# A change to a kernel

A Trainium2 kernel in raw Bass. Each change is traced through the code before it is run; then its result is given, and at the end why.

## The inputs

From the reference program:

~~~python
kernel_name = 'mk_hybrid_d1_jaxref_r8_c8f875'
~~~

The reference program's inputs, by name, type and shape:

~~~text
L0_attn_a_query: float32 [4, 256, 256]
L0_attn_a_w_q: float32 [256, 2048]
L0_attn_a_b_q: float32 [2048]
L0_attn_a_w_k: float32 [256, 2048]
L0_attn_a_b_k: float32 [2048]
L0_attn_a_w_v: float32 [256, 2048]
L0_attn_a_b_v: float32 [2048]
L0_attn_a_w_o: float32 [2048, 256]
L0_attn_a_b_o: float32 [256]
L0_attn_b_Wq: float32 [2048, 256]
L0_attn_b_Wk: float32 [2048, 256]
L0_attn_b_Wv: float32 [2048, 256]
L0_attn_b_Wg: float32 [2048, 256]
L0_attn_b_Wo: float32 [256, 2048]
L0_attn_b_Ws1: float32 [16, 256]
L0_attn_b_Ws2: float32 [1024, 16]
L0_attn_b_bs2: float32 [1024]
L0_attn_b_g_norm_weight: float32 [128]
L0_ffn_weight: int8 [256, 256]
L0_ffn_w_scale: float32 [256, 1]
L0_ffn_bias: float32 [256]
~~~

## The kernel

This version passes the check below. Parts that the changes do not touch are left out, as marked.

~~~python
from contextlib import ExitStack
import concourse.bass as bass
from concourse import mybir
F32 = mybir.dt.float32
F32R = mybir.dt.float32r
BF16 = mybir.dt.bfloat16
F16 = mybir.dt.float16
I8 = mybir.dt.int8
ALU = mybir.AluOpType
ACT = mybir.ActivationFunctionType
AX = mybir.AxisListType
P = 128
B, T, D = 4, 256, 256
HEADS = 16
PAIRS = HEADS // 2
TILES = B * T // P
C = D // P
HALF = B * T // 2
HT = TILES // 2
# ... lines 20 to 26 stand in the diff
RMS_EPS = 1e-5
QUANT_EPS = 1e-7
CLAMP = 32.0
ROUND = 12582912.0
K_ID, K_ZERO, K_NEG, K_TRI, K_COS, K_SIN, K_QCOS, K_QSIN, K_END = 0, 128, 256, 384, 768, 1024, 1280, 1536, 1792
A_TASKS = ["q0", "q1", "k0", "k1", "v0", "v1", "v2", "v3"]
B_TASKS = ["s", "q0", "q1", "z", "k0", "k1", "c0", "c1", "c2", "et", "c3"]
B_FILLS = [[0, 1, 2, 3, 4, 5], [6, 7, None, 8, 9, 10]]
NA, NB = len(A_TASKS), len(B_TASKS)
def layer_kernel(nc, x_in, a_wq, a_bq, a_wk, a_bk, a_wv, a_bv, a_wo, a_bo,
                 b_wq, b_wk, b_wv, b_wg, b_wo, b_ws1, b_ws2, b_bs2, b_gw,
                 f_w, f_ws, f_bias, consts, out):
    with ExitStack() as ctx:
        def sb(name, shape, dt=F32):
            return ctx.enter_context(nc.sbuf_tensor(name, shape, dt))
        def sem(name):
            return ctx.enter_context(nc.semaphore(name))
        ps = ctx.enter_context(nc.psum_tensor("ps", [P, 8, 512], F32))
        PJ = [ps[:, 0, :], ps[:, 1, :]]
        W_ = [ps[:, 2, :], ps[:, 3, :]]
        X_ = [ps[:, 4, :], ps[:, 5, :]]
        O_ = ps[:, 6, :]
        Y_ = ps[:, 7, :]
        const = sb("const", [P, K_END])
        ident = const[:, K_ID:K_ID + P]
        tri3 = const[:, K_TRI:K_TRI + 384]
# ... lines 53 to 65 stand in the diff
        wo = sb("wo", [P, 2, D])
        wos = sb("wos", [P, 2, D])
        qT = sb("qT", [P, 2, B * T])
        kT = sb("kT", [P, 2, B * T])
# ... lines 70 to 79 left out
        accT = sb("accT", [P, C, B * T])
        bv_b = sb("bv_b", [P, HD])
        bo_b = sb("bo_b", [P, D])
        bq = sb("bq", [P, HEADS])
        bqs = sb("bqs", [P, HEADS])
        bk = sb("bk", [P, HEADS])
        negmax = sb("negmax", [P, 2, 2])
# ... lines 87 to 94 stand in the diff
        es_lo = sb("es_lo", [P, HALF], F32R)
        sums = sb("sums", [P, 2 * P], F32R)
# ... lines 97 to 102 stand in the diff
        ok = sb("ok", [P, 2, 2, M])
        okmax = sb("okmax", [P, 4])
        oke = sb("oke", [P, 2, 2, M])
        oksum = sb("oksum", [P, 4])
        okinv = sb("okinv", [P, 4])
        qp = sb("qp", [P, 2, 2 * M])
        z0 = sb("z0", [P, 2, T])
        og = sb("og", [P, 4 * P])
        osq = wv[:, :, :].rearrange("p c n -> p (c n)")
# ... lines 112 to 127 left out
        qbT = sb("qbT", [P, C, B * T], BF16)
        w8 = sb("w8", [P, C, D // 4], mybir.dt.int32)
        w8b = sb("w8b", [P, C, D], BF16)
# ... lines 131 to 134 left out
        x_ld = [sem("x_ld%d" % b) for b in range(B)]
        const_ld = sem("const_ld")
        table_ld = sem("table_ld")
        bias_ld = sem("bias_ld")
        small_ld = sem("small_ld")
        cast_done = sem("cast_done")
# ... lines 141 to 147 stand in the diff
                self.stats, self.mv, self.eps, self.rstd, self.xn = (
                    sem(n + x) for x in ("stats", "mv", "eps", "rstd", "xn"))
        class Transposed:
            def __init__(self, n):
                self.tr_ps, self.hi, self.lo = (sem(n + x) for x in ("tr_ps", "hi", "lo"))
        class Ffn:
            def __init__(self, n, banks):
                self.amax, self.sc, self.rs, self.qm, self.qb, self.tr, self.qT, self.ps, self.y, self.y16, self.acc = (
                    sem(n + x) for x in ("amax", "sc", "rs", "qm", "qb", "tr", "qT", "ps", "y", "y16", "acc"))
                self.banks = banks
        norms = [Norm("ln%d_" % k) for k in range(4)]
        xts = [Transposed("xt%d_" % m) for m in range(2)]
# ... lines 160 to 167 stand in the diff
                self.score_ps, self.o_ps, self.y_ps, self.y_acc = (sem(n + x) for x in ("score_ps", "o_ps", "y_ps", "y_acc"))
                self.oT = sem(n + "oT")
                self.o_hi, self.o_lo, self.wo_hi, self.wo_lo = (sem(n + x) for x in ("o_hi", "o_lo", "wo_hi", "wo_lo"))
        a, b_ = Phase("a_"), Phase("b_")
        a_masked, a_max, a_exp, a_rinv, a_norm, a_pt_ps, a_pt = (sem("a_" + n) for n in ("masked", "max", "exp", "rinv", "norm", "pt_ps", "pt"))
        (b_es, b_es_hi, b_es_lo, b_sums, b_rotmul, b_rotcos, b_recip_done, b_rope, b_sc, b_okps, b_okn, b_okmax, b_oksub, b_okexp, b_oksum, b_okinv, b_qp1,
         b_qp, b_qt_ps, b_z, b_w2_ps, b_w2, b_oss, b_oms, b_orms, b_og0, b_og, b_ogt_ps, b_gt,
         b_wos) = (sem("b_" + n) for n in (
# ... lines 176 to 189 left out
        def _(sp):
            xv = x_in.rearrange("(n p) d -> p n d", p=P)
            sp.dma_start(acc[:, 0:2, :], xv[:, 0:2, :]).then_inc(x_ld[0], 16)
            sp.dma_start(const[:, 0:K_TRI], consts[:, 0:K_TRI]).then_inc(const_ld, 16)
            def load_qk(ph, wq_d, wk_d, cols):
                sp.dma_start(w_raw[:, 0, :, :], wq_d.rearrange("(c p) n -> p c n", p=P)[:, :, cols]).then_inc(ph.wqk_ld, 16)
                sp.dma_start(w_raw[:, 1, :, :], wk_d.rearrange("(c p) n -> p c n", p=P)[:, :, cols]).then_inc(ph.wqk_ld, 16)
            def load_v(cols):
                sp.dma_start(wv[:, :, :], a_wv.rearrange("(c p) n -> p c n", p=P)[:, :, cols]).then_inc(a.wv_ld, 16)
            def load_vg(cols):
                for o, w_d in ((0, b_wv), (2 * P, b_wg)):
                    sp.dma_start(wc[:, :, o:o + 2 * P], w_d.rearrange("(c p) n -> p c n", p=P)[:, :, cols]
                                 ).then_inc(b_.wv_ld, 16)
            def load_o(ph, wo_d, rows):
                sp.dma_start(wo[:, :, :], wo_d[rows, :].rearrange("(h p) n -> p h n", p=P)).then_inc(ph.wo_ld, 16)
            pair0 = slice(0, 2 * P)
            sp.dma_start(acc[:, 2:4, :], xv[:, 2:4, :]).then_inc(x_ld[1], 16)
            load_qk(a, a_wq, a_wk, pair0)
            for b in (2, 3):
                sp.dma_start(acc[:, 2 * b:2 * b + 2, :], xv[:, 2 * b:2 * b + 2, :]).then_inc(x_ld[b], 16)
            sp.dma_start(bq[:, :], a_bq).then_inc(bias_ld, 16)
            sp.dma_start(bk[:, :], a_bk).then_inc(bias_ld, 16)
            sp.dma_start(bv_b[:, :], a_bv.rearrange("(o n) -> o n", o=1).to_broadcast([P, HD])).then_inc(bias_ld, 16)
            sp.dma_start(bo_b[:, :], a_bo.rearrange("(o n) -> o n", o=1).to_broadcast([P, D])).then_inc(bias_ld, 16)
            load_v(pair0)
            load_o(a, a_wo, pair0)
            sp.dma_start(w8[:, :, :], f_w.rearrange("(c p) n -> p c n", p=P)).then_inc(small_ld, 16)
            sp.dma_start(ws_b[:, :], f_ws.rearrange("n o -> o n").to_broadcast([P, D])).then_inc(small_ld, 16)
# ... lines 218 to 232 stand in the diff
            sp.wait_ge(a.w_lo, a.splits * PAIRS)
            load_qk(b_, b_wq, b_wk, pair0)
            load_vg(pair0)
            sp.wait_ge(a.y_ps, B * PAIRS + 1)
            load_o(b_, b_wo, pair0)
            with sp.Fori(1, PAIRS) as i:
                cols = bass.ds(i * (2 * P), 2 * P)
                sp.wait_ge(b_.w_lo, b_.splits * i)
                load_qk(b_, b_wq, b_wk, cols)
                load_vg(cols)
                sp.wait_ge(b_.wo_hi, i)
                load_o(b_, b_wo, cols)
            ov = out.rearrange("(n p) d -> p n d", p=P)
            for b in range(B):
                sp.wait_ge(ffns[1].acc, b + 1)
                sp.dma_start(ov[:, 2 * b:2 * b + 2, :], acc[:, 2 * b:2 * b + 2, :]).then_inc(out_st, 16)
            sp.wait_ge(out_st, 16 * B)
        @block.gpsimd
# ... lines 251 to 260 stand in the diff
                g.tensor_scalar(var8[:, two], mv[:, two, 1], LN_EPS, None, ALU.add).then_inc(n.eps, 1)
                pool.wait_ge(n.eps, b + 1)
# ... lines 263 to 269 stand in the diff
                g.tensor_tensor(wo_lo[:, :, :], raw[:, :, :], wo_hi[:, :, :].bitcast(F32), ALU.subtract).then_inc(ph.wo_lo, 1)
            def ffn_add(f, b):
                two = slice(2 * b, 2 * b + 2)
                pool.wait_ge(ffns[f].y16, b + 1)
                g.tensor_tensor(acc[:, two, :], acc[:, two, :], y16[:, 2 * (b % 2):2 * (b % 2) + 2, :], ALU.add).then_inc(ffns[f].acc, 1)
            pool.wait_ge(init_done, 1)
            for b in range(B):
                ln_rsqrt(0, b)
# ... lines 278 to 283 stand in the diff
                return g.memset(accT[:, :, :], 0.0)
            g.memset(oT_hi[:, 1, :, :].bitcast(F32), 0.0)
            g.memset(oT_lo[:, 1, :, :].bitcast(F32), 0.0)
            zero_outputs()
            pool.wait_ge(norms[0].xn, TILES)
# ... lines 289 to 298 stand in the diff
            split_tail(b_, 0, 1)
            ln_rsqrt(1, 2)
            ffn_add(0, 0)
            ln_rsqrt(2, 0)
# ... lines 303 to 305 left out
            split_tail(b_, 0, 2)
            pool.wait_ge(a.y_acc, y_count(B - 1))
            zero_outputs().then_inc(b_.y_acc, 1)
            def rope_mul(n, m, k):
# ... lines 310 to 312 left out
                g.tensor_tensor(ap, ap, const[:, col:col + T].unsqueeze(1).to_broadcast([P, 2, T]), ALU.mult
                                ).then_inc(b_rotmul, 1)
            def exp_tail(phase, half):
                pool.wait_ge(b_es_hi, phase + 1)
                g.tensor_tensor(es_lo[:, :].rearrange("p (t m) -> p t m", t=HT), es[:, HT * half:HT * half + HT, :],
                                es_hi[:, :].bitcast(F32).rearrange("p (t m) -> p t m", t=HT), ALU.subtract).then_inc(b_es_lo, 1)
            def rms(x):
                pool.wait_ge(b_oss, x + 1)
                g.tensor_tensor(oms[:, :], oss[:, :], eps4[:, :], ALU.add).then_inc(b_oms, 1)
# ... lines 322 to 327 left out
            def b_body(i, last):
                x = i * B
                for b in range(B):
# ... lines 331 to 351 left out
                    if b == 2 and not last:
                        split_tail(b_, i + 1, 2)
# ... lines 354 to 357 left out
                    if b == 1 and not last:
                        split_tail(b_, i + 1, 1)
# ... lines 360 to 375 left out
            ffn_add(1, 2)
        @block.scalar
        def _(act):
            s = nc.scalar
# ... lines 380 to 392 stand in the diff
                s.activation(qbT[:, :, b * T:(b + 1) * T],
                             ps[:, ffns[f].banks[b], 0:D].bitcast(BF16).rearrange("p (c t) -> p c t", c=C), ACT.Copy
# ... lines 395 to 401 stand in the diff
            transposed(0, 1, 3)
            act.wait_ge(bias_ld, 16 * 4)
            s.activation(bqs[:, :], bq[:, :], ACT.Copy, scale=SCALE).then_inc(cast_done, 1)
            act.wait_ge(cast_done, 2)
            def a_qk(n, name, pair, half):
                bank, count, done = n
                m, h = "qk".index(name[0]), int(name[1])
                act.wait_ge(a.proj_ps, done)
                dst = (qT, kT)[m][:, h, half * HALF:(half + 1) * HALF]
                bias = (bqs, bk)[m][:, bass.ds(pair * 2 + h, 1)]
                s.activation(dst, PJ[bank], ACT.Identity, bias=bias, scale=(SCALE, 1.0)[m]).then_inc(a.proj_evac[bank], 1)
            def a_exp_step(x):
                for h in range(2):
                    act.wait_ge(a_max, 2 * x + h + 1)
                    for r, (lo, hi) in enumerate(((0, P), (P, 3 * P))):
                        last = s.activation(wt[:, h, lo:hi], wt[:, h, lo:hi], ACT.Exp, bias=negmax[:, h, r:r + 1],
                                            scale=(1.0, -1.0)[r], accum_out=rowsum[:, h, r:r + 1])
                    last.then_inc(a_exp, 1)
            def a_body(i, last):
                x = i * B
                for b in range(B):
                    rest = not (last and b >= 2)
                    half, pair = 1 - b // 2, i + b // 2
                    def fill(f):
                        k = 4 * b + f
                        if rest and b % 2 == 0:
                            bank, before = task(NA, i, k)
                            a_qk((bank, before, 2 * NA * i + NA + k + 1), A_TASKS[f], pair, half)
                    for h in range(2):
# ... lines 431 to 436 stand in the diff
                    if not (last and b == B - 1):
                        a_exp_step(x + b + 1)
                    act.wait_ge(a.o_ps, x + b + 1)
                    src = O_.rearrange("p (h t) -> p h t", h=2)
                    if last:
                        s.activation(oT, src, ACT.Copy).then_inc(a.oT, 1)
                    else:
                        s.activation(oT_hi[:, b // 2, :, (b % 2) * T:(b % 2 + 1) * T], src, ACT.Copy).then_inc(a.o_hi, 1)
                    if last and b == 2:
                        act.wait_ge(a.proj_ps, 2 * NA * PAIRS)
                        split_head(b_, 0, 0)
                        split_head(b_, 0, 1)
                    if last and b == 3:
                        split_head(b_, 0, 2)
# ... lines 451 to 454 left out
                    if b == 0 and not last:
                        for m in range(2):
                            act.wait_ge(a.proj_ps, 2 * NA * i + NA + 2 * m + 2)
                            split_head(a, i + 1, m)
            for f in range(4):
                a_qk((f % 2, f // 2, f + 1), A_TASKS[f], 0, 0)
# ... lines 461 to 468 stand in the diff
                a_body(i, False)
            a_body(PAIRS - 1, True)
            act.wait_ge(table_ld, 16)
# ... lines 472 to 477 stand in the diff
            def b_task(n, name, j, half, phase, recips=None):
                bank, count, done = n
                tl = slice(HT * half, HT * (half + 1))
                if name == "s":
                    act.wait_ge(b_.proj_evac[bank], count + 1)
                    s.activation(es[:, tl, :], clip.rearrange("p (t m) -> p t m", t=HT), ACT.Exp).then_inc(b_es, 1)
                    act.wait_ge(b_es, phase + 1)
                    s.activation(es_hi[:, :].rearrange("p (t m) -> p t m", t=HT), es[:, tl, :], ACT.Copy).then_inc(b_es_hi, 1)
                elif name[0] in "qk":
                    k = int(name[1])
                    act.wait_ge(b_.proj_ps, done)
                    if j >= 0:
                        act.wait_ge(b_rope, j)
                    s.activation(rot[:, k, :], PJ[bank], ACT.Copy)
                    s.activation(rot_s[0:M, k, :], PJ[bank][M:P, :], ACT.Copy)
                    s.activation(rot_s[M:P, k, :], PJ[bank][0:M, :], ACT.Copy).then_inc(b_.proj_evac[bank], 1)
                elif name == "z":
                    act.wait_ge(b_.proj_ps, done)
                    if recips is not None:
                        act.wait_ge(b_recip_done, recips)
                    s.activation(zs[:, :], PJ[bank], ACT.Copy).then_inc(b_.proj_evac[bank], 1)
                elif name == "et":
                    act.wait_ge(b_.proj_ps, done)
                    s.activation(esT[:, half * HALF:(half + 1) * HALF], PJ[bank], ACT.Copy).then_inc(b_.proj_evac[bank], 1)
                elif name[0] == "c":
                    k = int(name[1])
                    act.wait_ge(b_.proj_ps, done)
                    s.activation(v[:, HT * half + k, :], PJ[bank][:, 0:2 * P], ACT.Copy)
                    s.activation(gt[:, k % 2, :], PJ[bank][:, 2 * P:4 * P], ACT.Tanh, scale=0.5).then_inc(b_gt, 1)
# ... lines 507 to 509 left out
            def b_body(i, last):
                x = i * B
                for b in range(B):
# ... lines 513 to 531 left out
                    if b == 0:
                        act.wait_ge(b_.wo_ld, i * 16 + 16)
                        s.activation(wos[:, :, :], wo[:, :, :], ACT.Copy, scale=gwh[:, 0:1]).then_inc(b_wos, 1)
                    if b == 2 and not last:
                        act.wait_ge(b_.proj_ps, 2 * NB * i + 2 * NB)
# ... lines 537 to 540 left out
                    if b == 1 and not last:
                        s.activation(wo_hi[:, :, :], wo[:, :, :], ACT.Copy, scale=gwh[:, 0:1]).then_inc(b_.wo_hi, 1)
                    t(1 if first else 7)
                    if b == 1 and not last:
                        act.wait_ge(b_.proj_ps, 2 * NB * i + NB + 6)
                        split_head(b_, i + 1, 0)
# ... lines 547 to 549 left out
                    for k in range(4):
                        cols = slice(k * P, (k + 1) * P)
                        ins = s.activation(osq[:, cols], O_[:, cols], ACT.Square, scale=float(P) ** -0.5,
                                           accum_out=oss[:, k:k + 1])
                    ins.then_inc(b_oss, 1)
                    if b == 1 and not last:
                        split_head(b_, i + 1, 1)
# ... lines 557 to 562 left out
                    src = X_[1].rearrange("p (h t) -> p h t", h=2)
                    if last:
                        s.activation(oT, src, ACT.Copy).then_inc(b_.oT, 1)
                    else:
                        s.activation(oT_hi[:, b // 2, :, (b % 2) * T:(b % 2 + 1) * T], src, ACT.Copy).then_inc(b_.o_hi, 1)
                    if not (last and b == B - 1):
                        b_okexp_step(x + b + 1)
                    if not first:
                        t(9)
                    if first:
# ... lines 573 to 579 stand in the diff
                b_task((j % 2, j // 2, j + 1), name, rr, 0, 0)
                if name == "s":
                    ffn_copy(0, 3)
                if name == "c0":
                    transposed(1, 2, ffns[0].banks[2])
                if name == "c1":
                    transposed(1, 3, ffns[0].banks[3])
# ... lines 587 to 597 left out
        def _(dve):
# ... lines 599 to 607 left out
            def ln_scale(k, b):
                dve.wait_ge(norms[k].rstd, b + 1)
                for t in (2 * b, 2 * b + 1):
                    d.tensor_scalar(xn[:, t, :], acc[:, t, :], mv[:, t, 0:1], rstd[:, t:t + 1],
                                    ALU.subtract, ALU.mult).then_inc(norms[k].xn, 1)
            def tail(m, b, bank):
                cols = slice(b * T, (b + 1) * T)
                dve.wait_ge(xts[m].hi, b + 1)
                d.tensor_tensor(xT_lo[:, :, cols], ps[:, bank, :].rearrange("p (c t) -> p c t", c=C),
                                xT_hi[:, :, cols].bitcast(F32), ALU.subtract).then_inc(xts[m].lo, 1)
            def ffn_quant(f, b):
# ... lines 619 to 628 left out
                for t in (2 * b, 2 * b + 1):
                    d.tensor_scalar(qm[:, t % 2, :], xn[:, t, :], qrs[:, t:t + 1], ROUND, ALU.mult, ALU.add).then_inc(F.qm, 1)
# ... lines 631 to 633 left out
                d.tensor_scalar(qb[:, 2 * (b % 2):2 * (b % 2) + 2, :], qm[:, :, :], ROUND, None, ALU.subtract).then_inc(F.qb, 1)
            def ffn_out(f, b):
                F = ffns[f]
                dve.wait_ge(F.ps, b + 1)
                if b >= 1:
                    dve.wait_ge(F.y16, b)
                for t in (2 * b, 2 * b + 1):
                    ins = d.scalar_tensor_tensor(out=y32[:, t % 2, :], in0=ps[:, F.banks[b], (t % 2) * D:(t % 2 + 1) * D],
# ... lines 642 to 646 left out
                d.tensor_tensor(y16[:, 2 * (b % 2):2 * (b % 2) + 2, :], y32[:, :, :], fb_b[:, :].unsqueeze(1).to_broadcast([P, 2, D]),
                                ALU.add).then_inc(F.y16, 1)
# ... lines 649 to 652 left out
            for b in range(2, B):
                ln_stats(0, b, x_ld[b], 16)
            for b in range(B):
                tail(0, b, 2 + b)
# ... lines 657 to 664 stand in the diff
                d.tensor_tensor(v[:, HT * half + f, :], PJ[bank][:, 0:2 * P], bv_b[:, bass.ds(pair * (2 * P), 2 * P)],
                                ALU.add).then_inc(a.proj_evac[bank], 1)
            def a_max_step(x):
                for h in range(2):
                    dve.wait_ge(a.score_ps, 2 * x + h + 1)
                    d.tensor_tensor(wt[:, h, 0:P], W_[h][:, 0:P], const[:, K_NEG:K_NEG + P], ALU.add).then_inc(a_masked, 1)
                    d.tensor_tensor_reduce(wt[:, h, P:3 * P], W_[h][:, P:3 * P], const[:, K_ZERO:K_ZERO + 2 * P], -1.0, 3e38,
                                           ALU.add, ALU.min, negmax[:, h, 1:2])
                    dve.wait_ge(a_masked, 2 * x + h + 1)
                    d.tensor_reduce(negmax[:, h, 0:1], wt[:, h, 0:P], AX.X, ALU.max, negate=True).then_inc(a_max, 1)
            def a_norm_step(x):
# ... lines 676 to 678 left out
                for h in range(2):
                    dve.wait_ge(a_rinv, 2 * x + h + 1)
                    for r, (lo, hi) in enumerate(((0, P), (P, 3 * P))):
                        ins = d.tensor_scalar(wt[:, h, lo:hi], wt[:, h, lo:hi], rinv[:, h, r:r + 1], None, ALU.mult)
                    ins.then_inc(a_norm, 1)
            def out_tail(ph, x, b, bank):
                half, cols = b // 2, slice((b % 2) * T, (b % 2 + 1) * T)
                dve.wait_ge(ph.o_hi, x + 1)
                d.tensor_tensor(oT_lo[:, half, :, cols], bank.rearrange("p (h t) -> p h t", h=2),
                                oT_hi[:, half, :, cols].bitcast(F32), ALU.subtract).then_inc(ph.o_lo, 1)
            def add_group(ph, x, b):
                c, half = group(b)
                cols = slice(half * HALF, (half + 1) * HALF)
                dve.wait_ge(ph.y_ps, x + 1)
                d.tensor_tensor(accT[:, c, cols], Y_, accT[:, c, cols], ALU.add).then_inc(ph.y_acc, 1)
            def add_y(ph, x, b):
                dve.wait_ge(ph.y_ps, x + 2)
                d.tensor_tensor(acc[:, 2 * b:2 * b + 2, :], Y_.rearrange("p (t n) -> p t n", t=2),
                                acc[:, 2 * b:2 * b + 2, :], ALU.add).then_inc(ph.y_acc, 1)
            def a_body(i, last):
                x = i * B
                for b in range(B):
                    rest = not (last and b >= 2)
                    half, pair = 1 - b // 2, i + b // 2
# ... lines 703 to 736 left out
                    if last and b == 3:
                        ln_stats(2, 0, ffns[0].acc, 1)
                        ffn_out(0, 1)
            a_max_step(0)
            dve.wait_ge(bias_ld, 16 * 4)
            for f in range(4):
                n = 4 + f
# ... lines 744 to 749 stand in the diff
            ln_stats(1, 3, a.y_acc, y_count(3))
            ln_stats(2, 1, ffns[0].acc, 2)
            ln_scale(2, 0)
            ln_scale(2, 1)
            ln_scale(1, 2)
# ... lines 755 to 760 stand in the diff
                dve.wait_ge(b_.proj_evac[n[0]], n[1] + 1)
                col = (K_QCOS, K_COS)[m]
                ap = rot[:, k, :].rearrange("p (b t) -> p b t", b=2)
                d.tensor_tensor(ap, ap, const[:, col:col + T].unsqueeze(1).to_broadcast([P, 2, T]), ALU.mult
                                ).then_inc(b_rotcos, 1)
            def b_rope_add(r1, k, m, half):
                dve.wait_ge(b_rotcos, r1)
                dve.wait_ge(b_rotmul, r1)
                d.tensor_tensor((qT, kT)[m][:, k, half * HALF:(half + 1) * HALF], rot[:, k, :], rot_s[:, k, :],
                                ALU.add).then_inc(b_rope, 1)
            def b_clip_s(n, phase):
                bank, before, done = n
                dve.wait_ge(b_.proj_ps, done)
                d.tensor_scalar(clip, PJ[bank], -CLAMP, CLAMP, ALU.max, ALU.min).then_inc(b_.proj_evac[bank], 1)
            def b_recip(n, half, k):
                if n is not None:
                    dve.wait_ge(b_.proj_evac[n[0]], n[1] + 1)
                d.reciprocal(enz[:, HT * half + k, :], zs[:, k * P:(k + 1) * P]).then_inc(b_recip_done, 1)
            def b_gate(n, phase, k, half):
                dve.wait_ge(b_gt, HT * phase + k + 1)
                d.scalar_tensor_tensor(out=G[:, HT * half + k, :], in0=gt[:, k % 2, :], scalar=1.0,
                                       in1=PJ[n[0]][:, 2 * P:4 * P], op0=ALU.add, op1=ALU.mult
                                       ).then_inc(b_.proj_evac[n[0]], 1)
            def b_mask(dst, src, ready, count, done):
                dve.wait_ge(ready, count)
                d.tensor_tensor(dst, src[:, 0:384], tri3, ALU.mult).then_inc(done, 1)
# ... lines 787 to 789 left out
            def b_okn_max(x, b, phase):
                dve.wait_ge(b_recip_done, HT * phase + 2 * (b % 2) + 2)
# ... lines 792 to 800 left out
                d.tensor_tensor(oke[:, :, :, :].rearrange("p t h m -> p (t h) m"), ok[:, :, :, :].rearrange("p t h m -> p (t h) m"),
                                okmax[:, :].unsqueeze(2).to_broadcast([P, 4, M]), ALU.add).then_inc(b_oksub, 1)
            def b_slots(x):
# ... lines 804 to 811 left out
                d.tensor_tensor(ap, ap, okinv[:, :].unsqueeze(2).to_broadcast([P, 4, M]), ALU.mult).then_inc(b_qp, 1)
            def b_body(i, last):
                x = i * B
                for b in range(B):
# ... lines 816 to 862 left out
                    d.tensor_tensor(og[:, :].rearrange("p (a n) -> p a n", a=4), og[:, :].rearrange("p (a n) -> p a n", a=4),
                                    orms[:, :].unsqueeze(2).to_broadcast([P, 4, P]), ALU.mult).then_inc(b_og, 1)
# ... lines 865 to 898 left out
            ln_stats(2, 2, ffns[0].acc, 3)
            b_rope_add(2, 1, 0, 0)
            ln_stats(2, 3, ffns[0].acc, 4)
# ... lines 902 to 908 left out
            ln_scale(2, 3)
            b_gate(n0(6), 0, 0, 0)
            tail(1, 2, ffns[0].banks[2])
            b_gate(n0(7), 0, 1, 0)
# ... lines 913 to 921 stand in the diff
            ln_stats(3, 3, b_.y_acc, y_count(3))
            ffn_out(1, 2)
            ln_scale(3, 3)
            ffn_quant(1, 3)
            ffn_out(1, 3)
            dve.wait_ge(ffns[1].y16, B)
            dve.wait_ge(ffns[1].acc, B - 1)
            d.tensor_tensor(acc[:, TILES - 2:TILES, :], acc[:, TILES - 2:TILES, :], y16[:, 2:4, :], ALU.add).then_inc(ffns[1].acc, 1)
        @block.tensor
        def _(pe):
            mm, tr = nc.tensor.matmul, nc.tensor.transpose
            def transpose_x(m, b, bank):
                pe.wait_ge(norms[2 * m].xn, 2 * b + 2)
                for c in range(C):
                    for t in range(2):
                        o = (2 * c + t) * P
                        ins = tr(ps[:, bank, o:o + P], xn[:, 2 * b + t, c * P:(c + 1) * P], ident)
                ins.then_inc(xts[m].tr_ps, 1)
            def ffn_transpose(f, b, ready=None):
                F = ffns[f]
                pe.wait_ge(F.qb, b + 1)
                if ready is not None:
                    pe.wait_ge(*ready)
                dst = ps[:, F.banks[b], 0:D].bitcast(BF16)
                for c in range(C):
# ... lines 947 to 950 left out
            def ffn_product(f, b):
                F = ffns[f]
                pe.wait_ge(F.qT, b + 1)
                for t in range(2):
                    for c in range(C):
                        o = (2 * b + t) * P
                        ins = mm(ps[:, F.banks[b], t * D:(t + 1) * D], qbT[:, c, o:o + P], w8b[:, c, :],
                                 start=(c == 0), stop=(c == C - 1))
# ... lines 959 to 967 stand in the diff
                if not (isinstance(before, int) and before == 0):
                    pe.wait_ge(ph.proj_evac[bank], before)
            def proj_qk(ph, n, name, pair, half):
                m, h = "qk".index(name[0]), int(name[1])
                if h == 0:
                    pe.wait_ge(ph.w_lo, pair * ph.splits + m + 1)
                cols = slice(half * HALF, (half + 1) * HALF)
                terms = [(c, w, x) for c in range(C) for w, x in ((w_hi, xT_hi), (w_hi, xT_lo), (w_lo, xT_hi))]
# ... lines 976 to 984 stand in the diff
                name = A_TASKS[f]
                if name[0] in "qk":
# ... lines 987 to 994 stand in the diff
                t0 = b * T
                for h in range(2):
                    if not (isinstance(x, int) and x == 0):
                        pe.wait_ge(a_max, 2 * x + h - 1)
                    for r, (lo, hi) in enumerate(((0, P), (P, 3 * P))):
                        ins = mm(W_[h][:, lo:hi], qT[:, h, t0 + r * P:t0 + (r + 1) * P], kT[:, h, t0:t0 + hi - lo],
                                 start=True, stop=True)
                    ins.then_inc(a.score_ps, 1)
            def a_body(i, last):
                x = i * B
                for b in range(B):
                    rest = not (last and b >= 2)
                    half, pair = 1 - b // 2, i + b // 2
                    def fill(f):
                        if rest:
                            bank, before = task(NA, i, 4 * b + f)
                            a_task((bank, before, None), f + 4 * (b % 2), pair, half)
                    for h in range(2):
                        pe.wait_ge(a_norm, 2 * (x + b) + h + 1)
                        for dst, src in ((0, 0), (P, P), (2 * P, 2 * P)):
                            ins = tr(X_[h][:, dst:dst + P], wt[:, h, src:src + P], ident)
# ... lines 1016 to 1019 left out
                    if not (last and b == B - 1):
                        nb = (b + 1) % B
                        kk = {0: -8 + 2, 1: 2, 2: 2, 3: 8 + 2}[b]
                        a_scores(x + b + 1, nb, [evacuated(task(NA, i, kk + u)) for u in range(2)])
# ... lines 1024 to 1048 left out
                    if last and b == 2:
                        for bank in range(2):
                            pe.wait_ge(a.proj_evac[bank], NA * PAIRS)
# ... lines 1052 to 1054 left out
            def out_group(ph, i, b):
                x = i * B + b
                c, half = group(b)
                pe.wait_ge(ph.y_acc, x + 1)
                if b == 1:
                    pe.wait_ge(ph.wo_lo, i + 1)
                if b % 2 == 1:
                    pe.wait_ge(ph.o_hi, x + 1)
# ... lines 1063 to 1065 left out
                if b % 2 == 1:
                    pe.wait_ge(ph.o_lo, x + 1)
                for h in range(2):
                    ins = mm(Y_, wo_hi[:, h, c * P:(c + 1) * P], oT_lo[:, half, h, :], start=False, stop=(h == 1))
                ins.then_inc(ph.y_ps, 1)
            def out_proj(ph, b, w):
                pe.wait_ge(ph.oT, b + 1)
                pe.wait_ge(ph.y_acc, y_count(b) - 1)
                for t in range(2):
                    tile = slice((2 * b + t) * P, (2 * b + t + 1) * P)
                    for h in range(2):
                        mm(Y_[:, t * D:(t + 1) * D], oT[:, h, t * P:(t + 1) * P], w[:, h, :], start=(h == 0), stop=False)
                    for c in range(C):
                        o = t * D + c * P
                        ins = mm(Y_[:, o:o + P], accT[:, c, tile], ident, start=False, stop=(c == C - 1))
                ins.then_inc(ph.y_ps, 1)
            pe.wait_ge(const_ld, 16)
            transpose_x(0, 0, 2)
            transpose_x(0, 1, 3)
            pe.wait_ge(xts[0].lo, 2)
            for j in range(NA):
# ... lines 1087 to 1089 left out
                if j == 4:
                    pe.wait_ge(xts[0].lo, 4)
                    a_scores(0, 0, [(0, 2), (1, 2)])
                a_task((j % 2, j // 2, None), j, 0, 0)
            with pe.Fori(0, PAIRS - 1) as i:
                a_body(i, False)
            a_body(PAIRS - 1, True)
# ... lines 1097 to 1115 stand in the diff
                elif name == "z":
                    pe.wait_ge(b_es_lo, phase + 1)
                    by_tile = lambda ap: ap.rearrange("p (b t m) -> p b t m", b=2, t=2)
                    for part in (es_hi, es_lo):
                        mm(PJ[bank], sums[:, 0:P], part[:, :], start=(part is es_hi), stop=False)
                        ins = mm(by_tile(PJ[bank])[:, :, 1, :], sums[:, P:2 * P], by_tile(part[:, :])[:, :, 0, :],
                                 start=False, stop=(part is es_lo))
                    ins.then_inc(b_.proj_ps, 1)
                elif name == "et":
                    for t in range(HT):
                        ins = tr(PJ[bank][:, t * P:(t + 1) * P], es[:, HT * half + t, :], ident)
                    ins.then_inc(b_.proj_ps, 1)
                else:
                    k = int(name[1])
                    if k == 0:
                        pe.wait_ge(b_.w_lo, pair * b_.splits + 3)
                    for c in range(C):
                        vg_chunk(bank, k, half, c)
            def vg_chunk(bank, k, half, c):
                tile = slice((HT * half + k) * P, (HT * half + k + 1) * P)
                for t, (x, w) in enumerate(((xT_hi, wc_hi), (xT_hi, wc_lo), (xT_lo, wc_hi))):
                    ins = mm(PJ[bank], x[:, c, tile], w[:, c, :], start=(c == 0 and t == 0), stop=(c == C - 1 and t == 2))
                if c == C - 1:
                    ins.then_inc(b_.proj_ps, 1)
# ... lines 1140 to 1159 left out
            def b_body(i, last):
                x = i * B
                for b in range(B):
                    rest = not (last and b >= 2)
                    first = b % 2 == 0
                    half, pair = 1 - b // 2, i + b // 2
# ... lines 1166 to 1258 left out
            pe.wait_ge(s1_done, 4)
# ... lines 1260 to 1304 left out
~~~

## The check

Each version is built for the chip and then run in the instruction-level simulator with its race detector on. The run must end, and the outputs must be finite and agree with the reference within bounds. A version can fail by a data race, a semaphore race, a deadlock, NaN or inf, wrong values, a read of memory that it has not written, or a refusal by the build. The simulator fills memory that was never written with NaN and refuses most reads of bytes that still belong to an earlier tile.

## Change 1, to the kernel above

~~~diff
--- before.py
+++ after.py
@@ -20,7 +20,8 @@
 HD = HEADS * P
 M = 64
 RANK = 16
-BIAS_ROW = 32
+QUAD = 32
+STACK = 3 * QUAD
 SCALE = float(P) ** -0.5
 MASKED = -1e10
 LN_EPS = 1e-5
@@ -53,13 +54,14 @@
         ident_bf = sb("ident_bf", [P, P], BF16)
         acc = sb("acc", [P, TILES, D])
         xn = sb("xn", [P, TILES, D])
-        xT = sb("xT", [P, C, B * T])
         xT_hi = sb("xT_hi", [P, C, B * T], F32R)
         xT_lo = sb("xT_lo", [P, C, B * T], F32R)
         w_raw = sb("w_raw", [P, 2, C, 2 * P])
         w_hi = sb("w_hi", [P, 2, C, 2 * P], F32R)
         w_lo = sb("w_lo", [P, 2, C, 2 * P], F32R)
         wv = sb("wv", [P, C, 2 * P])
+        wv_hi = sb("wv_hi", [P, C, 2 * P], F32R)
+        wv_lo = sb("wv_lo", [P, C, 2 * P], F32R)
         wc = sb("wc", [P, C, 4 * P])
         wc_hi = sb("wc_hi", [P, C, 4 * P], F32R)
         wc_lo = sb("wc_lo", [P, C, 4 * P], F32R)
@@ -87,8 +89,11 @@
         rowsum = sb("rowsum", [P, 2, 2])
         rinv = sb("rinv", [P, 2, 2])
         ws1 = sb("ws1", [P, C, RANK])
-        s1 = sb("s1", [P, B * T])
-        ws2 = sb("ws2", [P, HEADS * M])
+        ws1_hi = sb("ws1_hi", [P, C, 3, 32], F32R)
+        ws1_lo = sb("ws1_lo", [P, C, 3, 32], F32R)
+        s1b = sb("s1b", [P, 1])
+        s1s = sb("s1s", [P, B * T], F32R)
+        ws2s = sb("ws2s", [P, HEADS * M], F32R)
         rot = sb("rot", [P, 2, HALF])
         rot_s = sb("rot_s", [P, 2, HALF])
         es_hi = sb("es_hi", [P, HALF], F32R)
@@ -97,6 +102,7 @@
         zs = sb("zs", [P, HALF])
         es = sb("es", [P, TILES, 2 * M])
         esT = sb("esT", [P, B * T])
+        ws2 = esT[:, :]
         enz = sb("enz", [P, TILES, 2 * M])
         gt = sb("gt", [P, 2, 2 * P])
         G = bv_b[:, :].rearrange("p (t n) -> p t n", t=TILES)
@@ -141,7 +147,10 @@
         gwh_done = sem("gwh_done")
         init_done = sem("init_done")
         ones_done = sem("ones_done")
-        s1_ps, s1_done = sem("s1_ps"), sem("s1_done")
+        z0_done = sem("z0_done")
+        s1_ps, s1_hi, s1_done = sem("s1_ps"), sem("s1_hi"), sem("s1_done")
+        ws1_hi_done, ws1_done = sem("ws1_hi_done"), sem("ws1_done")
+        ws2_hi_done, ws2_done = sem("ws2_hi_done"), sem("ws2_done")
         out_st = sem("out_st")
         class Norm:
             def __init__(self, n):
@@ -160,8 +169,9 @@
         ffns = [Ffn("f0_", (0, 1, 6, 7)), Ffn("f1_", (0, 1, 0, 1))]
         class Phase:
             def __init__(self, n):
+                self.name = n
                 self.wqk_ld, self.wv_ld, self.wo_ld = (sem(n + x) for x in ("wqk_ld", "wv_ld", "wo_ld"))
-                self.splits = {"a_": 2, "b_": 3}[n]
+                self.splits = 3
                 self.w_hi, self.w_lo = sem(n + "w_hi"), sem(n + "w_lo")
                 self.proj_ps = sem(n + "proj_ps")
                 self.proj_evac = [sem(n + "proj_evac0"), sem(n + "proj_evac1")]
@@ -218,15 +228,17 @@
             sp.dma_start(fb_b[:, :], f_bias.rearrange("(o n) -> o n", o=1).to_broadcast([P, D])).then_inc(small_ld, 16)
             sp.dma_start(ws1[:, :, :], b_ws1.rearrange("(c p) n -> p c n", p=P)).then_inc(small_ld, 16)
             sp.dma_start(gw[:, :], b_gw.rearrange("(p o) -> p o", o=1)).then_inc(small_ld, 16)
-            sp.wait_ge(init_done, 5)
-            sp.dma_start(ws2[0:RANK, :], b_ws2).then_inc(small_ld, 16)
-            sp.dma_start(ws2[BIAS_ROW:BIAS_ROW + 1, :], b_bs2.rearrange("(o n) -> o n", o=1)).then_inc(small_ld, 16)
+            sp.wait_ge(init_done, 2)
+            for q in range(3):
+                sp.dma_start(ws2[q * QUAD:q * QUAD + RANK, :], b_ws2).then_inc(small_ld, 16)
+            for q in (0, 2):
+                bias_row = q * QUAD + RANK
+                sp.dma_start(ws2[bias_row:bias_row + 1, :], b_bs2.rearrange("(o n) -> o n", o=1)).then_inc(small_ld, 16)
             sp.dma_start(const[:, K_TRI:K_END], consts[:, K_TRI:K_END]).then_inc(table_ld, 16)
             with sp.Fori(1, PAIRS) as i:
                 cols = bass.ds(i * (2 * P), 2 * P)
                 sp.wait_ge(a.w_lo, a.splits * i)
                 load_qk(a, a_wq, a_wk, cols)
-                sp.wait_ge(a.proj_ps, 2 * NA * i)
                 load_v(cols)
                 sp.wait_ge(a.wo_lo, i)
                 load_o(a, a_wo, cols)
@@ -251,10 +263,11 @@
         def _(pool):
             g = nc.gpsimd
             g.memset(minus_half[:, :], -0.5).then_inc(init_done, 1)
-            g.memset(s1[:, :], 0.0).then_inc(init_done, 1)
+            g.memset(ws2[:, :], 0.0).then_inc(init_done, 1)
             g.memset(eps4[:, :], RMS_EPS).then_inc(init_done, 1)
-            g.memset(ws2[:, :], 0.0).then_inc(init_done, 1)
-            g.memset(z0[:, :, :], 0.0).then_inc(init_done, 1)
+            g.memset(ws1_hi[:, :, :, :].bitcast(F32), 0.0).then_inc(init_done, 1)
+            g.memset(ws1_lo[:, :, :, :].bitcast(F32), 0.0).then_inc(init_done, 1)
+            g.memset(z0[:, :, :], 0.0).then_inc(z0_done, 1)
             def ln_rsqrt(k, b):
                 n, two = norms[k], slice(2 * b, 2 * b + 2)
                 pool.wait_ge(n.mv, 2 * b + 2)
@@ -263,7 +276,8 @@
                 g.tensor_tensor(rstd[:, two], var8[:, two], minus_half[:, two], ALU.pow).then_inc(n.rstd, 1)
             def split_tail(ph, n, m):
                 pool.wait_ge(ph.w_hi, ph.splits * n + m + 1)
-                raw, hi, lo = (wc, wc_hi, wc_lo) if m == 2 else (w[:, m, :, :] for w in (w_raw, w_hi, w_lo))
+                value = {"a_": (wv, wv_hi, wv_lo), "b_": (wc, wc_hi, wc_lo)}[ph.name]
+                raw, hi, lo = value if m == 2 else (w[:, m, :, :] for w in (w_raw, w_hi, w_lo))
                 g.tensor_tensor(lo[:, :, :], raw[:, :, :], hi[:, :, :].bitcast(F32), ALU.subtract).then_inc(ph.w_lo, 1)
             def split_out_tail(ph, n, raw):
                 pool.wait_ge(ph.wo_hi, n + 1)
@@ -278,6 +292,7 @@
                 if b == 1:
                     split_tail(a, 0, 0)
             split_tail(a, 0, 1)
+            split_tail(a, 0, 2)
             def zero_outputs():
                 g.memset(wo_hi[:, :, :].bitcast(F32), 0.0)
                 g.memset(wo_lo[:, :, :].bitcast(F32), 0.0)
@@ -289,10 +304,15 @@
             pool.wait_ge(bias_ld, 16 * 4)
             g.tensor_tensor(acc[:, :, :], acc[:, :, :], bo_b[:, :].unsqueeze(1).to_broadcast([P, TILES, D]), ALU.add
                             ).then_inc(a.y_acc, 1)
+            pool.wait_ge(ws1_hi_done, 1)
+            dup = ws1[:, :, :].unsqueeze(2).to_broadcast([P, C, 3, RANK])
+            g.tensor_tensor(ws1_lo[:, :, :, 0:RANK], dup, ws1_hi[:, :, :, 0:RANK].bitcast(F32), ALU.subtract
+                            ).then_inc(ws1_done, 1)
             with pool.Fori(0, PAIRS - 1) as i:
                 split_tail(a, i + 1, 0)
                 split_tail(a, i + 1, 1)
                 split_out_tail(a, i, wo)
+                split_tail(a, i + 1, 2)
             ln_rsqrt(1, 0)
             ln_rsqrt(1, 1)
             split_tail(b_, 0, 0)
@@ -380,13 +400,19 @@
             act.wait_ge(const_ld, 16)
             s.activation(ident_bf[:, :], ident, ACT.Copy).then_inc(cast_done, 1)
             def split_head(ph, n, m):
-                act.wait_ge(ph.wv_ld if m == 2 else ph.wqk_ld, n * 32 + 32)
-                raw, hi = (wc[:, :, :], wc_hi[:, :, :]) if m == 2 else (w_raw[:, m, :, :], w_hi[:, m, :, :])
+                if m < 2:
+                    act.wait_ge(ph.wqk_ld, n * 32 + 32)
+                    raw, hi = w_raw[:, m, :, :], w_hi[:, m, :, :]
+                elif ph is a:
+                    act.wait_ge(a.wv_ld, n * 16 + 16)
+                    raw, hi = wv[:, :, :], wv_hi[:, :, :]
+                else:
+                    act.wait_ge(b_.wv_ld, n * 32 + 32)
+                    raw, hi = wc[:, :, :], wc_hi[:, :, :]
                 s.activation(hi, raw, ACT.Copy).then_inc(ph.w_hi, 1)
             def transposed(m, b, bank):
                 act.wait_ge(xts[m].tr_ps, b + 1)
                 src, cols = ps[:, bank, :].rearrange("p (c t) -> p c t", c=C), slice(b * T, (b + 1) * T)
-                s.activation(xT[:, :, cols], src, ACT.Copy)
                 s.activation(xT_hi[:, :, cols], src, ACT.Copy).then_inc(xts[m].hi, 1)
             def ffn_copy(f, b):
                 act.wait_ge(ffns[f].tr, b + 1)
@@ -395,7 +421,8 @@
                              ).then_inc(ffns[f].qT, 1)
             def s1_copy(b):
                 act.wait_ge(s1_ps, b + 1)
-                s.activation(s1[0:RANK, b * T:(b + 1) * T], ps[0:RANK, ffns[0].banks[b], 0:T], ACT.Copy).then_inc(s1_done, 1)
+                s.activation(s1s[0:STACK, b * T:(b + 1) * T], ps[0:STACK, ffns[0].banks[b], 0:T], ACT.Identity,
+                             bias=s1b[0:STACK, :]).then_inc(s1_hi, 1)
             split_head(a, 0, 0)
             split_head(a, 0, 1)
             transposed(0, 0, 2)
@@ -431,6 +458,9 @@
                         act.wait_ge(a_pt_ps, 2 * (x + b) + h + 1)
                         s.activation(wt2[:, h, :], X_[h][:, 0:384], ACT.Copy).then_inc(a_pt, 1)
                         fill(h)
+                    if b == 2 and not last:
+                        act.wait_ge(a.proj_ps, 2 * NA * i + 2 * NA)
+                        split_head(a, i + 1, 2)
                     if b == 1 and not last:
                         act.wait_ge(a.wo_ld, i * 16 + 16)
                         s.activation(wo_hi[:, :, :], wo[:, :, :], ACT.Copy).then_inc(a.wo_hi, 1)
@@ -461,8 +491,14 @@
                 if f == 0:
                     transposed(0, 2, 4)
                     transposed(0, 3, 5)
+                if f == 1:
+                    split_head(a, 0, 2)
             a_exp_step(0)
-            act.wait_ge(small_ld, 16 * 7)
+            act.wait_ge(small_ld, 16 * 10)
+            act.wait_ge(init_done, 5)
+            s.activation(ws1_hi[:, :, :, 0:RANK], ws1[:, :, :].unsqueeze(2).to_broadcast([P, C, 3, RANK]), ACT.Copy
+                         ).then_inc(ws1_hi_done, 1)
+            s.activation(ws2s[0:STACK, :], ws2[0:STACK, :], ACT.Copy).then_inc(ws2_hi_done, 1)
             s.activation(w8b[:, :, :], w8[:, :, :].bitcast(I8), ACT.Copy).then_inc(cast_done, 1)
             s.activation(gwh[:, :], gw[:, :], ACT.Copy, scale=0.5).then_inc(gwh_done, 1)
             with act.Fori(0, PAIRS - 1) as i:
@@ -472,6 +508,7 @@
             s.activation(sums[:, :], const[:, K_TRI:K_TRI + 2 * P], ACT.Copy).then_inc(b_sums, 1)
             transposed(1, 0, ffns[0].banks[0])
             transposed(1, 1, ffns[0].banks[1])
+            act.wait_ge(ones_done, 1)
             s1_copy(0)
             s1_copy(1)
             ffn_copy(0, 2)
@@ -573,7 +610,7 @@
                         t(4)
                     if last and b == 2:
                         ffn_copy(1, 0)
-            act.wait_ge(init_done, 5)
+            act.wait_ge(z0_done, 1)
             act.wait_ge(gwh_done, 1)
             for j, name in enumerate(B_TASKS[:-1]):
                 rr = {"k0": 1, "k1": 2}.get(name, -1)
@@ -657,8 +694,14 @@
                 if b == 1:
                     ln_scale(0, 2)
                     ln_scale(0, 3)
-            dve.wait_ge(init_done, 2)
-            d.memset(s1[BIAS_ROW:BIAS_ROW + 1, :], 1.0).then_inc(ones_done, 1)
+            dve.wait_ge(const_ld, 16)
+            d.tensor_tensor(s1b[:, :], const[:, K_ID + RANK:K_ID + RANK + 1],
+                            const[:, K_ID + 2 * QUAD + RANK:K_ID + 2 * QUAD + RANK + 1], ALU.add).then_inc(ones_done, 1)
+            def s1_tail(b):
+                dve.wait_ge(s1_hi, b + 1)
+                low, cols = slice(QUAD, QUAD + RANK), slice(b * T, (b + 1) * T)
+                d.tensor_tensor(s1s[low, cols], ps[low, ffns[0].banks[b], 0:T], s1s[low, cols].bitcast(F32),
+                                ALU.subtract).then_inc(s1_done, 1)
             def a_v(n, f, pair, half):
                 bank, before, done = n
                 dve.wait_ge(a.proj_ps, done)
@@ -744,6 +787,9 @@
                 a_v((n % 2, n // 2, n + 1), f, 0, 0)
                 if f == 0:
                     a_norm_step(0)
+            dve.wait_ge(ws2_hi_done, 1)
+            low = slice(2 * QUAD, 3 * QUAD)
+            d.tensor_tensor(ws2s[low, :], ws2[low, :], ws2s[low, :].bitcast(F32), ALU.subtract).then_inc(ws2_done, 1)
             with dve.Fori(0, PAIRS - 1) as i:
                 a_body(i, False)
             a_body(PAIRS - 1, True)
@@ -755,6 +801,8 @@
             tail(1, 0, ffns[0].banks[0])
             ffn_quant(0, 2)
             tail(1, 1, ffns[0].banks[1])
+            s1_tail(0)
+            s1_tail(1)
             ln_scale(1, 3)
             ffn_quant(0, 3)
             def b_rope_cos(n, k, m):
@@ -913,9 +961,11 @@
             b_scores(0)
             tail(1, 3, ffns[0].banks[3])
             b_gate(n0(8), 0, 2, 0)
+            s1_tail(2)
             b_okn_max(0, 0, 0)
             b_slots(0)
             b_recip(None, 0, 2)
+            s1_tail(3)
             with dve.Fori(0, PAIRS - 1) as i:
                 b_body(i, False)
             b_body(PAIRS - 1, True)
@@ -959,9 +1009,10 @@
                 ins.then_inc(F.ps, 1)
             def s1_product(b):
                 pe.wait_ge(xts[1].lo, b + 1)
-                for c in range(C):
-                    ins = mm(ps[0:RANK, ffns[0].banks[b], 0:T], ws1[:, c, :], xT[:, c, b * T:(b + 1) * T],
-                             start=(c == 0), stop=(c == C - 1))
+                terms = [(c, w, x) for c in range(C) for w, x in ((ws1_hi, xT_hi), (ws1_hi, xT_lo), (ws1_lo, xT_hi))]
+                for t, (c, w, x) in enumerate(terms):
+                    ins = mm(ps[0:STACK, ffns[0].banks[b], 0:T], w[:, c, :, :].rearrange("p q r -> p (q r)"),
+                             x[:, c, b * T:(b + 1) * T], start=(t == 0), stop=(t == len(terms) - 1))
                 ins.then_inc(s1_ps, 1)
             def free(ph, n):
                 bank, before, _ = n
@@ -976,9 +1027,11 @@
                 for t, (c, w, x) in enumerate(terms):
                     ins = mm(PJ[n[0]], w[:, m, c, h * P:(h + 1) * P], x[:, c, cols], start=(t == 0), stop=(t == len(terms) - 1))
                 ins.then_inc(ph.proj_ps, 1)
-            def proj_tile(bank_ap, w, tile):
-                for c in range(C):
-                    ins = mm(bank_ap, xT[:, c, tile * P:(tile + 1) * P], w[:, c, :], start=(c == 0), stop=(c == C - 1))
+            def proj_v(bank_ap, tile):
+                cols = slice(tile * P, (tile + 1) * P)
+                terms = [(c, x, w) for c in range(C) for x, w in ((xT_hi, wv_hi), (xT_hi, wv_lo), (xT_lo, wv_hi))]
+                for t, (c, x, w) in enumerate(terms):
+                    ins = mm(bank_ap, x[:, c, cols], w[:, c, :], start=(t == 0), stop=(t == len(terms) - 1))
                 return ins
             def a_task(n, f, pair, half):
                 free(a, n)
@@ -987,8 +1040,8 @@
                     proj_qk(a, n, name, pair, half)
                 else:
                     if name == "v0":
-                        pe.wait_ge(a.wv_ld, pair * 16 + 16)
-                    proj_tile(PJ[n[0]][:, 0:2 * P], wv, HT * half + int(name[1])).then_inc(a.proj_ps, 1)
+                        pe.wait_ge(a.w_lo, pair * a.splits + 3)
+                    proj_v(PJ[n[0]][:, 0:2 * P], HT * half + int(name[1])).then_inc(a.proj_ps, 1)
             def a_scores(x, b, keys_ready):
                 for bank, count in keys_ready:
                     pe.wait_ge(a.proj_evac[bank], count)
@@ -1097,19 +1150,20 @@
             ffn_product(0, 1)
             transpose_x(1, 0, ffns[0].banks[0])
             transpose_x(1, 1, ffns[0].banks[1])
+            pe.wait_ge(ws1_done, 1)
             s1_product(0)
             s1_product(1)
             ffn_transpose(0, 2)
             pe.wait_ge(s1_done, 2)
-            pe.wait_ge(ones_done, 1)
+            pe.wait_ge(ws2_done, 1)
             def b_task(n, j, pair, half, phase):
                 free(b_, n)
                 name, bank = B_TASKS[j], n[0]
                 if name == "s":
                     for t in range(HT):
                         tile = HT * half + t
-                        ins = mm(PJ[bank][:, t * P:(t + 1) * P], s1[:, tile * P:(tile + 1) * P],
-                                 ws2[:, bass.ds(pair * P, P)], start=True, stop=True)
+                        ins = mm(PJ[bank][:, t * P:(t + 1) * P], s1s[0:STACK, tile * P:(tile + 1) * P],
+                                 ws2s[0:STACK, bass.ds(pair * P, P)], start=True, stop=True)
                     ins.then_inc(b_.proj_ps, 1)
                 elif name[0] in "qk":
                     proj_qk(b_, n, name, pair, half)
~~~

### Trace

1. The hunks, in order.
- `BIAS_ROW` gives way to `QUAD` = 32 and `STACK` = 96.
- `xT` is removed; `wv_hi`, `wv_lo` (F32R) are added.
- `s1`, `ws2` become `ws1_hi/lo` [P,2,3,32], `s1b`, `s1s`, `ws2s`; `ws2` aliases `esT`.
- New semaphores: `z0_done`, `s1_hi`, `ws1_hi_done`, `ws1_done`, `ws2_hi_done`, `ws2_done`.
- `splits` is 3 in both phases.
- SP: waits `init_done` 2, issues five `ws2` DMAs, drops the `a.proj_ps` wait before `load_v`.
- Pool: new memsets, `split_tail(a, n, 2)`, the `ws1_lo` subtraction.
- ACT: `split_head` for `wv`, no `xT` copy, `s1_copy` on 96 partitions, `small_ld` 160, `ws1_hi` and `ws2s` copies, new waits.
- DVE: `s1b`, `s1_tail`, the in-place `ws2s[64:96]` subtraction.
- PE: three-term `s1_product` and `proj_v`, task "s" on `[0:STACK]`, new waits.

2. Space. Removed: `xT`, 8192 B per partition. Added: 2×2048 + 2×768 + 4 B. `s1s` and `ws2s` replace tensors of 4096 B each. The total falls, and there are six more semaphores.

3. Does `small_ld` reach exactly 160? The DMAs are `w8`, `ws_b`, `fb_b`, `ws1`, `gw` (5), three `ws2` blocks and two bias rows: 10. `act.wait_ge(small_ld, 16 * 10)` is the full count, and only the full count means landed, per the Trainium skill, "DMA: Bandwidth & Descriptors". Whether an old wait at 16×7 survives in the omitted lines is not visible.

4. `init_done`. The increments are `minus_half` 1, `ws2` 2, `eps4` 3, `ws1_hi` 4, `ws1_lo` 5, all from Pool and all over 128 partitions, so each Q7 core runs its share in FIFO order. `sp.wait_ge(init_done, 2)` puts the `ws2` DMAs after the memset. `act.wait_ge(init_done, 5)` precedes the `ws1_hi` write. Pool rewrites `ws1_lo` after `pool.wait_ge(ws1_hi_done, 1)`, which follows ACT's wait at 5, so its own memset has completed. `z0` gets `act.wait_ge(z0_done, 1)` at the old place.

5. Do `a.w_hi` and `a.w_lo` count in the order m = 0, 1, 2? ACT issues (0,0), (0,1), then (0,2) at `f == 1`. In body i it issues (i+1,0), (i+1,1) at b=0 and (i+1,2) at b=2. Pool waits 3n+m+1: 1, 2, 3; for i=0 4, 5, 6; for i=3 13, 14, 15; for i=6 22, 23, 24. The total is 24, equal to `a.splits * PAIRS`. PE waits `pair*3+m+1` for q/k and `pair * a.splits + 3` for v0, which are the matching values.

6. Can `load_v` overwrite `wv` under a reader now that the `a.proj_ps` wait is gone? PE no longer reads `wv`; the readers are ACT's copy and Pool's subtraction. `sp.wait_ge(a.w_lo, a.splits * i)` is 3 for i=1 and 21 for i=7, the increment of `split_tail(a, i-1, 2)`, which itself waited for the ACT copy. The same wait leaves one `a.wv_ld` DMA in flight, so `n * 16 + 16` has one meaning. The alias `osq` on `wv` is written in phase b, after PE has waited for `a.w_lo` 24.

7. Can `wv_hi` be rewritten under `proj_v`? The prologue gives `a.proj_ps` 8. Body i adds four tasks per b, and b=1 holds the last v tasks of pair i, ending at 16i+16. ACT waits `2 * NA * i + 2 * NA` = 16, 64 (i=3), 112 (i=6), exactly that point. Pool's `wv_lo` write follows through `a.w_hi`. The next reader, v0 at b=3, waits for 3(i+1)+3.

8. Is there a cycle in phase a? In the prologue PE's v0 needs `w_lo` 3, which needs `w_hi` 3, which needs `a_qk` f=1 and the `wv` DMA; neither depends on v0. Pool's `ws1_hi_done` wait comes after its `a.y_acc` increment. ACT reaches that increment after `a_exp_step(0)`, fed by DVE's `a_max_step(0)`, which precedes `dve.wait_ge(ws2_hi_done, 1)`. In the loop, Pool's order (m0, m1, `wo`, m2) matches ACT's (b=0, b=0, b=1, b=2). SP's load for pair i+1 needs `w_lo` 3(i+1) from body i−1, b=2, and is consumed in body i. Every wait points backwards.

9. Values of the stacked product. `ws1_hi/lo` hold three copies in columns 0:16 of each 32-block and zeros elsewhere, so PSUM rows 0–15, 32–47 and 64–79 hold s1 and the other rows up to 95 hold 0. The first matmul has `start=(t == 0)`. `s1b` is identity column 16 plus column 80, so it is 1 on partitions 16 and 80.
- `s1s`: hi on 0–15, 1 on 16, lo on 32–47 after `s1_tail`, hi on 64–79, 1 on 80.
- `ws2s`: hi on 0–15, bias hi on 16, hi on 32–47, lo on 64–79, bias lo on 80, zeros from the memset elsewhere.
The sum is hi·hi + lo·hi + hi·lo + bias. All 96 rows of both operands are written, so no NaN enters.

10. The alias `ws2 = esT`. Both are 1024 fp32 wide. The last read of `ws2` is DVE's subtraction, which increments `ws2_done`. `pe.wait_ge(ws2_done, 1)` precedes every b task, and ACT's "et" write waits for `b_.proj_ps`. The same chain carries ACT's rows 0:64 of `ws2s` to PE through `ws2_hi_done`.

11. Banks 0 and 1. The sequence per bank is `tail(1, b)`, then `s1_product` (waits `xts[1].lo`), `s1_copy` (`s1_ps`), `s1_tail` (`s1_hi`), and the PE b tasks after `pe.wait_ge(s1_done, 2)`. `s1_done` now comes from the last reader, DVE, so no two engines share a bank. `s1_tail(0)` depends only on DVE work printed above it, and `pe.wait_ge(ws1_done, 1)` covers both `ws1` halves. `s1b` is read after `ones_done`.

12. Banks 6 and 7. `s1_tail(2)` needs `tail(1, 2)`, and `s1_tail(3)` needs `tail(1, 3)`; both come earlier on DVE. `pe.wait_ge(s1_done, 4)` covers both DVE reads. The positions of `s1_copy(2)`, `s1_copy(3)` and of PE's neighbours around that wait are left out, so a cycle or an early bank write there cannot be traced.

13. Legality. Pool touches only SBUF. `s1_tail` has one PSUM input. The two-SBUF-input DVE operations start both inputs in one quadrant (0 for `s1b`, 64 for `ws2s`). The new DMAs are fp32 to fp32 with no cast. Matmul outputs are 256 or 128 columns, inside a bank, starting at partition 0. On float32r matmuls with 96 output or 96 contraction partitions, the Trainium skill, "PSUM — Partial Sum Buffer", says only that float32r forces the full column group; it does not say whether the build accepts these shapes, so the point stays open.

14. Weighing. The printed lines show no fault. Three points remain open: the 96-partition float32r matmuls (a refusal, met first if real), the omitted ordering around banks 6 and 7, and a possible stale `small_ld` wait. The riskiest new access is the reload of `wv` without the old PE wait, closed by `sp.wait_ge(a.w_lo, a.splits * i)`, with `wv_hi` closed by `act.wait_ge(a.proj_ps, 2 * NA * i + 2 * NA)`. The version is expected to pass.

Verdict before the run: it passes the check (chance of passing: 66 in 100).

### Result

The version passed the check. It also gave the right result on a Trainium2 chip.

## Why change 1 passed

A near version failed with a data race:

~~~text
RaceCondition: Serialization hazard (Pool instruction with Q7 core 4 reading SBUF partitions 64-79 then Pool instruction with Q7 core 0 reading SBUF partitions 64-79): the earlier instruction is Pool instruction #29 and engine Pool is only synchronized with Pool instructions through #21 when the current instruction issues; two Q7 cores both reading, or both writing, the same 16 SBUF partitions at the same time can corrupt data and hang the Pool engine (seen on trn2 hardware). Make the Pool engine wait for the earlier instruction's completion before it issues the current one.
Earlier instruction:
[cut]
~~~

From that version to this one:

~~~diff
--- before.py
+++ after.py
@@ -309,7 +309,4 @@
             g.tensor_tensor(ws1_lo[:, :, :, 0:RANK], dup, ws1_hi[:, :, :, 0:RANK].bitcast(F32), ALU.subtract
                             ).then_inc(ws1_done, 1)
-            pool.wait_ge(ws2_hi_done, 1)
-            low = slice(2 * QUAD, 3 * QUAD)
-            g.tensor_tensor(ws2s[low, :], ws2[low, :], ws2s[low, :].bitcast(F32), ALU.subtract).then_inc(ws2_done, 1)
             with pool.Fori(0, PAIRS - 1) as i:
                 split_tail(a, i + 1, 0)
@@ -791,4 +788,7 @@
                 if f == 0:
                     a_norm_step(0)
+            dve.wait_ge(ws2_hi_done, 1)
+            low = slice(2 * QUAD, 3 * QUAD)
+            d.tensor_tensor(ws2s[low, :], ws2[low, :], ws2s[low, :].bitcast(F32), ALU.subtract).then_inc(ws2_done, 1)
             with dve.Fori(0, PAIRS - 1) as i:
                 a_body(i, False)
~~~

The easiest place to break was the new in-place low half of `ws2s`: `d.tensor_tensor(ws2s[low, :], ws2[low, :], ws2s[low, :].bitcast(F32), ALU.subtract)` on partitions 64 to 95. It is the one added subtraction outside PSUM whose operands start away from partition 0, and it holds because DVE issues it, behind `dve.wait_ge(ws2_hi_done, 1)`, with both inputs in one quadrant.

The near version issued it on Pool, right after the `ws1_lo` subtraction. The rule comes from the message: two Q7 cores must not both read, or both write, the same 16 partitions unless Pool waits for the earlier instruction's completion. The pair is likely `ws1_lo` (#29, all 128 partitions, core 4 on 64-79) and the `ws2s` subtraction (core 0 on 64-79). `pool.wait_ge(ws2_hi_done, 1)` waits for ACT, whose `ws2s` copy does not wait for `ws1_done`.

The Trainium skill, "GPSIMD Engine Reference", agrees that consecutive Pool instructions are no barrier between cores.

`ws1_lo` also stands in the passing kernel. Its next Pool neighbour is `split_tail`, again over all 128 partitions, so each core keeps its own. A Pool version with a wait on `ws1_done`: not run. The near version on a chip: not run.

The trace in hindsight. The forecast was right. Steps 5 to 7 recount correctly (24; 3 and 21; 16, 64, 112) and close the `wv` reload. Steps 10 and 13 cleared the `ws2s` subtraction by `ws2_hi_done`, `ws2_done` and the shared start at 64, but did not see that its place on DVE is what avoids the Pool core hazard; step 4 noted the 128-partition span for the memsets alone. Steps 3 and 12 declared left-out lines; steps 7, 8 and 11 leaned on left-out `fill` calls and waits unannounced. The pass settles, for build and simulator, the 96-partition float32r matmuls, banks 6 and 7, and the `small_ld` wait; the chip run gave right values.

To carry over. When a change adds an elementwise instruction on a partition slice that does not start at 0, check its engine: on Pool, if it and an earlier Pool instruction have different Q7 cores both reading, or both writing, the same 16 partitions, Pool needs a wait for the earlier instruction's completion or an explicit drain between them, and a wait on another engine's semaphore supplies one only if that engine already knew that Pool instruction complete, from its own waits or through other engines.
